# A change to a kernel

A Trainium2 kernel in Tile. Each change is traced through the code before it is run; then its result is given, and at the end why.

## The inputs

From the reference program:

~~~python
kernel_name = 'mk_recurrent_d1_jaxref_r2_9a3359'
_drawn_inputs = setup_inputs
def setup_inputs(seed: int=0):
    np.random.seed(seed)
    _w = jnp.asarray
    def _L0_attn_setup():
        import jax, jax.numpy as jnp
        import numpy as np
        D_MODEL = 512
        N_HEADS = 16
        D_K = D_MODEL // N_HEADS
        WINDOW = 256
        NEG_INF = -1e+30
        key = jax.random.key(seed)
        ks = jax.random.split(key, 9)
        d = D_MODEL
        scale = 0.02
        return {'x': jax.random.normal(ks[0], (1, 1024, d), dtype=jnp.float32), 'Wq': jax.random.normal(ks[1], (d, d), dtype=jnp.float32) * scale, 'bq': jax.random.normal(ks[2], (d,), dtype=jnp.float32) * scale, 'Wk': jax.random.normal(ks[3], (d, d), dtype=jnp.float32) * scale, 'bk': jax.random.normal(ks[4], (d,), dtype=jnp.float32) * scale, 'Wv': jax.random.normal(ks[5], (d, d), dtype=jnp.float32) * scale, 'bv': jax.random.normal(ks[6], (d,), dtype=jnp.float32) * scale, 'Wo': jax.random.normal(ks[7], (d, d), dtype=jnp.float32) * scale, 'bo': jax.random.normal(ks[8], (d,), dtype=jnp.float32) * scale}
    _L0_attn_in = _L0_attn_setup()
    def _L0_ffn_setup():
        import jax, jax.numpy as jnp
        import numpy as np
        MAX_VAL = 100.0
        key = jax.random.key(seed)
        k1, k2, k3 = jax.random.split(key, 3)
        B, S, D_IN, D_OUT = (4, 4096, 512, 512)
        x = jax.random.normal(k1, (B, S, D_IN), dtype=jnp.float32)
        weights = jax.random.normal(k2, (D_OUT, D_IN), dtype=jnp.float32)
        scale = jnp.ones((D_OUT,), dtype=jnp.float32)
        bias = jax.random.normal(k3, (D_OUT,), dtype=jnp.float32)
        return {'x': x, 'weights': weights, 'scale': scale, 'bias': bias}
    _L0_ffn_in = _L0_ffn_setup()
    _d = {'L0_attn_x': _L0_attn_in['x'], 'L0_attn_Wq': _L0_attn_in['Wq'], 'L0_attn_bq': _L0_attn_in['bq'], 'L0_attn_Wk': _L0_attn_in['Wk'], 'L0_attn_bk': _L0_attn_in['bk'], 'L0_attn_Wv': _L0_attn_in['Wv'], 'L0_attn_bv': _L0_attn_in['bv'], 'L0_attn_Wo': _L0_attn_in['Wo'], 'L0_attn_bo': _L0_attn_in['bo'], 'L0_ffn_weights': _L0_ffn_in['weights'], 'L0_ffn_scale': _L0_ffn_in['scale'], 'L0_ffn_bias': _L0_ffn_in['bias']}
    _x0 = _d['L0_attn_x']
    _d['L0_attn_x'] = jax.random.normal(jax.random.fold_in(jax.random.key(seed), 1), (8, 1024, 512), dtype=_x0.dtype)
    del _x0
    return _d
def setup_inputs(seed=0):
    import zlib
    import numpy as np
    out = dict(_drawn_inputs(seed))
    spreads = {'L0_ffn_scale': (1.0, 0.2)}
    factors = {'L0_attn_bq': 22.212, 'L0_attn_bk': 64.0, 'L0_ffn_bias': 3.253}
    for name, (base, spread) in spreads.items():
        noise = np.random.default_rng([zlib.crc32(name.encode()), seed]).standard_normal(out[name].shape)
        drawn = base * np.exp(spread * noise) if base else spread * noise
        out[name] = jnp.asarray(drawn.astype(out[name].dtype))
    for name, factor in factors.items():
        out[name] = (out[name] * factor).astype(out[name].dtype)
    return out
~~~

## The kernel

This version passes the check below.

~~~python
import math
from contextlib import ExitStack
import concourse.bass as bass
import concourse.tile as tile
from concourse import mybir
from concourse.masks import make_identity
from concourse._compat import with_exitstack
F32 = mybir.dt.float32
BF16 = mybir.dt.bfloat16
AF = mybir.ActivationFunctionType
ALU = mybir.AluOpType
AX = mybir.AxisListType
P = 128
B = 8
L = 1024
D = 512
H = 16
DK = D // H
WINDOW = 256
NT = L // P
NC = D // P
NH = P // DK
HALF = 512
EPS = 1e-5
MAX_VAL = 100.0
MASKED = -1e30
LOWEST = -3.0e38
SCALE = 1.0 / math.sqrt(DK)
NW = L // WINDOW
MT = P // NW
assert MT == 32 and DK == 32 and NW == 4
S_QUADS = [
    [(4, 0, 512)],
    [(5, 0, 512)],
    [(6, 0, 512)],
    [(7, 0, 512)],
    [(7, 512, 1024)],
    [(4, 512, 640), (6, 512, 896)],
    [(5, 512, 768), (1, 0, 256)],
    [(3, 0, 512)],
    [(0, 0, 128), (2, 0, 384)],
]
T_QUADS = [
    [(1, 0, 0)],
    [(1, 1, 0)],
    [(1, 2, 0)],
    [(1, 3, 0)],
    [(1, 4, 0)],
    [(1, 5, 128), (1, 7, 384)],
    [(1, 6, 256), (0, 2, 256)],
    [(0, 0, 0)],
    [(0, 1, 128), (0, 3, 384)],
]
NQ = len(T_QUADS)
assert NQ == len(S_QUADS)
FIRST = {1: 0, 0: 6}
LAST = {1: 6, 0: 8}
TOTAL = {1: 0, 0: 7}
@with_exitstack
def tile_gated_window_attention(
    ctx: ExitStack,
    tc: tile.TileContext,
    x: bass.AP,
    wq: bass.AP,
    bq: bass.AP,
    wk: bass.AP,
    bk: bass.AP,
    wv: bass.AP,
    bv: bass.AP,
    wo: bass.AP,
    bo: bass.AP,
    fw: bass.AP,
    fscale: bass.AP,
    fbias: bass.AP,
    out: bass.AP,
):
    nc = tc.nc
    PSUM = bass.MemoryType.PSUM
    def pool(name, bufs, **kw):
        return ctx.enter_context(tc.tile_pool(name=name, bufs=bufs, **kw))
    const = pool("const", 1)
    xpool = pool("xpool", 4)
    xres = pool("xres", 2)
    seq = pool("seq", 2)
    vpool = pool("vpool", 16)
    qk = pool("qk", 3)
    heads = pool("heads", 4)
    probs = pool("probs", 2)
    total = pool("total", 1)
    tmp = pool("tmp", 6)
    parts = pool("parts", 1)
    rows_p = pool("rows", 2)
    small = pool("small", 4)
    spill = pool("spill", 2, space=bass.MemoryType.DRAM)
    ps_q = pool("ps_q", 1, space=PSUM)
    ps_a = pool("ps_a", 2, space=PSUM)
    ps_t = pool("ps_t", 2, space=PSUM)
    def bank(name, dtype=F32, n=512):
        return ps_t.tile([P, n], dtype, tag="bank", name=name)
    def temp(name):
        return tmp.tile([P, D], F32, tag="tmp", name=name)
    def tokens(a, b, it):
        return a[b].rearrange("(w m) d -> m w d", w=NW)[it * MT : (it + 1) * MT]
    xt = {}
    def load_x(b, it):
        t = xpool.tile([P, D], F32, tag="x", name=f"x_{b}_{it}")
        nc.sync.dma_start(t, tokens(x, b, it))
        xt[b, it] = t
    for it in range(4):
        load_x(0, it)
    ident = const.tile([P, P], F32, name="ident")
    make_identity(nc, ident)
    identb = const.tile([P, P], BF16, name="identb")
    nc.vector.tensor_copy(identb, ident)
    neg_half = const.tile([P, 4], F32, name="neg_half")
    nc.gpsimd.memset(neg_half, -0.5)
    ones = const.tile([P, DK], F32, name="ones")
    nc.gpsimd.memset(ones, 1.0)
    neg1 = const.tile([P, P], BF16, name="neg1")
    nc.gpsimd.memset(neg1, -1.0)
    after = const.tile([P, P], BF16, name="after")
    place_of = const.tile([P, P], BF16, name="place_of")
    stage = const.tile([P, P], F32, name="stage")
    nc.gpsimd.memset(after, 0.0)
    nc.gpsimd.memset(stage, 0.0)
    for h in range(NH):
        nc.vector.tensor_copy(
            stage[h * MT : (h + 1) * MT, :].rearrange("r (m w) -> r m w", w=NW),
            ident[h * MT : (h + 1) * MT, h * MT : (h + 1) * MT].unsqueeze(2).to_broadcast([MT, MT, NW]),
        )
        rows = after[h * MT : (h + 1) * MT, :].rearrange("r (m w) -> r m w", w=NW)
        nc.gpsimd.affine_select(
            out=rows, in_=rows, compare_op=ALU.is_ge, fill=MASKED, base=0,
            pattern=[[-1, MT], [0, NW]], channel_multiplier=1,
        )
    nc.vector.tensor_copy(place_of, stage)
    bq_c = const.tile([P, NC], F32, name="bq_c")
    bk_c = const.tile([P, NC], F32, name="bk_c")
    bv_c = const.tile([P, NC], F32, name="bv_c")
    with nc.allow_non_contiguous_dma(reason="three 2 KiB bias vectors, once"):
        for t, src in ((bq_c, bq), (bk_c, bk), (bv_c, bv)):
            nc.scalar.dma_start(t, src.rearrange("(c p) -> p c", p=P))
    rows = {}
    for name, src in (("bo", bo), ("fscale", fscale), ("fbias", fbias)):
        t = const.tile([P, D], F32, name=f"{name}_r")
        nc.scalar.dma_start(t, src.partition_broadcast(P))
        rows[name] = t
    wT = {}
    copies = [0]
    def evacuate(dst, src):
        copies[0] += 1
        if copies[0] % 2:
            nc.vector.tensor_copy(dst, src)
        else:
            nc.scalar.copy(dst, src)
    staged = {}
    def fetch_weight(name, src, where, tag):
        st = where.tile([P, NC, D], F32, tag=tag, name=f"{name}_st")
        for half in range(2):
            nc.scalar.dma_start(
                st[:, half * 2 : half * 2 + 2, :],
                src[half * 2 * P : (half + 1) * 2 * P, :].rearrange("(o p) d -> p o d", p=P),
            )
        staged[name] = st
    def turn_weight(name):
        st = staged.pop(name)
        dst = const.tile([P, NC, D], BF16 if name == "fw" else F32, name=f"{name}T")
        for c in range(NC):
            ps = bank(f"{name}T_{c}")
            for o in range(NC):
                nc.tensor.transpose(
                    ps[:, o * P : (o + 1) * P], st[:, o, c * P : (c + 1) * P], ident
                )
            if name == "fw":
                sg = temp(f"sign_{c}")
                nc.vector.tensor_scalar(sg, ps, 0.0, 2.0, ALU.is_ge, ALU.mult)
                nc.vector.tensor_scalar(dst[:, c, :], sg, -1.0, None, ALU.add)
            elif name == "wo":
                nc.vector.tensor_scalar(dst[:, c, :], ps, 0.5, None, ALU.mult)
            else:
                evacuate(dst[:, c, :], ps)
        wT[name] = dst
    xnT = {}
    def norm_work(b, half):
        its = range(4 * half, 4 * half + 4)
        mv, rstd, xn = {}, {}, {}
        def stats(i, it):
            if i == 0:
                mv[0] = small.tile([P, 4, 2], F32, tag="mv", name=f"mv_{b}_{half}")
            st = small.tile([P, 6], F32, tag="st", name=f"st_{b}_{it}")
            nc.vector.bn_stats(st, xt[b, it])
            nc.vector.bn_aggr(mv[0][:, i, :], st)
        def scale():
            rstd[0] = small.tile([P, 4], F32, tag="rstd", name=f"rstd_{b}_{half}")
            nc.vector.tensor_scalar(rstd[0], mv[0][:, :, 1], EPS, None, ALU.add)
            nc.gpsimd.tensor_tensor(rstd[0], rstd[0], neg_half, ALU.pow)
        def normalise(i, it):
            xn[it] = temp(f"xn_{b}_{it}")
            nc.vector.tensor_scalar(
                xn[it], xt.pop((b, it)), mv[0][:, i, 0:1], rstd[0][:, i : i + 1],
                ALU.subtract, ALU.mult,
            )
        def turn(i, it):
            if (b, half) not in xnT:
                xnT[b, half] = seq.tile([P, NC, HALF], F32, tag="xnT", name=f"xnT_{b}_{half}")
            ps = bank(f"xnT_ps_{b}_{it}")
            x = xn.pop(it)
            for c in range(NC):
                nc.tensor.transpose(ps[:, c * P : (c + 1) * P], x[:, c * P : (c + 1) * P], ident)
            nc.scalar.copy(
                xnT[b, half][:, :, i * P : (i + 1) * P], ps.rearrange("p (c t) -> p c t", c=NC)
            )
        ahead = [(0, lambda i=i, it=it: stats(i, it)) for i, it in enumerate(its)]
        ahead.append((0, scale))
        then = [
            ((0, lambda i=i, it=it: normalise(i, it)), (0.5, lambda i=i, it=it: turn(i, it)))
            for i, it in enumerate(its)
        ]
        return ahead, then
    def xn_cols(b, it):
        return xnT[b, it // 4][:, :, (it % 4) * P : (it % 4 + 1) * P]
    vt, qt, kt, gd = {}, {}, {}, {}
    def product(name, pairs, cost, after):
        hold = []
        def chunk(i, n, pair):
            if i == 0:
                hold.append(bank(name))
            lhsT, rhs = pair()
            nc.tensor.matmul(hold[0], lhsT=lhsT, rhs=rhs, start=(i == 0), stop=(i == n - 1))
            if i == n - 1:
                after(hold[0])
        n = len(pairs)
        return [(cost, lambda i=i, pair=pair: chunk(i, n, pair)) for i, pair in enumerate(pairs)]
    def values_work(b, it):
        def after(ps):
            vt[b, it] = vpool.tile([P, D], F32, tag="v", name=f"v_{b}_{it}")
            nc.scalar.copy(vt[b, it], ps)
        return product(
            f"v_ps_{b}_{it}",
            [(lambda c=c: (xn_cols(b, it)[:, c, :], wT["wv"][:, c, :])) for c in range(NC)],
            0.86,
            after,
        )
    def heads_work(b, g, half, which):
        w, bias, into = {"q": ("wq", bq_c, qt), "k": ("wk", bk_c, kt)}[which]
        def after(ps):
            if (b, g) not in into:
                into[b, g] = qk.tile([P, L], F32, tag=which, name=f"{which}_{b}_{g}")
            nc.scalar.activation(
                into[b, g][:, half * HALF : (half + 1) * HALF], ps, AF.Identity,
                bias=bias[:, g : g + 1], scale=1.0,
            )
        return product(
            f"{which}_ps_{b}_{g}_{half}",
            [
                (lambda c=c: (wT[w][:, c, g * P : (g + 1) * P], xnT[b, half][:, c, :]))
                for c in range(NC)
            ],
            0.86,
            after,
        )
    def gate_work(b, it):
        part, y, t = {}, {}, {}
        def split(k):
            if k == 0:
                for i in range(3):
                    part[i] = parts.tile([P, NC, P], BF16, tag=f"x{i}", name=f"x{i}_{b}_{it}")
                part["rest"] = parts.tile([P, NC, P], F32, tag="rest", name=f"rest_{b}_{it}")
            src = xn_cols(b, it) if k == 0 else part["rest"]
            nc.vector.tensor_copy(part[k], src)
            nc.gpsimd.tensor_tensor(
                part["rest"] if k == 0 else part[2], src, part[k], ALU.subtract
            )
        def after(ps):
            y[0] = temp(f"y_{b}_{it}")
            nc.vector.tensor_tensor(y[0], ps, rows["fscale"], ALU.mult)
            nc.gpsimd.tensor_tensor(y[0], y[0], rows["fbias"], ALU.add)
        def squash():
            nc.vector.tensor_scalar(y[0], y[0], MAX_VAL, -MAX_VAL, ALU.min, ALU.max)
            t[0] = temp(f"t_{b}_{it}")
            nc.scalar.activation(t[0], y[0], AF.Tanh, scale=0.5)
        def finish():
            nc.vector.scalar_tensor_tensor(t[0], t[0], 1.0, y[0], ALU.add, ALU.mult)
            if b not in gd:
                gd[b] = spill.tile([NT, P, D], F32, tag="g", name=f"g_{b}")
            nc.sync.dma_start(gd[b][it], t[0])
        main = product(
            f"y_ps_{b}_{it}",
            [(lambda i=i, c=c: (part[i][:, c, :], wT["fw"][:, c, :])) for i in range(3) for c in range(NC)],
            0.22,
            after,
        )
        return [(0, lambda: split(0)), (0, lambda: split(1))], main, [(0, squash), (0, finish)]
    def gates_work(b, its):
        units = [gate_work(b, it) for it in its]
        work = []
        for i, (pre, main, post) in enumerate(units):
            if i == 0:
                work += [pre[0], (0.3, lambda: None), pre[1], (0.3, lambda: None)]
            behind = list(units[i - 1][2]) if i else []
            front = list(units[i + 1][0]) if i + 1 < len(units) else []
            for k, atom in enumerate(main):
                work.append(atom)
                if k == 3 and behind:
                    work.append(behind[0])
                if k == 9 and behind:
                    work.append(behind[1])
            work += front[:1] + [(0.3, lambda: None)] + front[1:] + [(0.3, lambda: None)]
        work += [(0.9, lambda: None), units[-1][2][0], (0.9, lambda: None), units[-1][2][1]]
        return work
    mt = const.tile([P, NT, P], BF16, name="mt")
    nc.gpsimd.memset(mt, 0.0)
    pm = const.tile([P, 2, NT, NH], F32, name="pm")
    nc.gpsimd.memset(pm, LOWEST)
    shift = {}
    def quad(name):
        return ps_q.tile([P, NH, 512], F32, tag="quad", name=name)
    def head_rows(h):
        return slice(h * DK, (h + 1) * DK)
    def maxima_quad(b, g, n):
        sc = quad(f"s_{b}_{g}_{n}")
        at = 0
        for i, lo, hi in S_QUADS[n]:
            own = lo <= i * P < hi
            w = hi - lo
            for h in range(NH):
                nc.tensor.matmul(
                    sc[:, h, at : at + w],
                    lhsT=qt[b, g][head_rows(h), i * P : (i + 1) * P],
                    rhs=kt[b, g][head_rows(h), lo:hi],
                    start=(at == 0),
                    stop=not own,
                    skip_group_check=True,
                )
            if own:
                for h in range(NH):
                    nc.tensor.matmul(
                        sc[:, h, at + w - P : at + w],
                        lhsT=place_of[head_rows(h), :],
                        rhs=after[head_rows(h), :],
                        start=False,
                        stop=True,
                        skip_group_check=True,
                    )
            at += w
        at = 0
        for i, lo, hi in S_QUADS[n]:
            w = hi - lo
            nc.vector.tensor_reduce(
                pm[:, 0 if lo == 0 else 1, i, :], sc[:, :, at : at + w], AX.X, ALU.max
            )
            at += w
    def shift_parts(half):
        its = slice(half * 4, half * 4 + 4)
        m = small.tile([P, 4, NH], F32, tag="m", name="m")
        nc.vector.tensor_tensor(m, pm[:, 0, its, :], pm[:, 1, its, :], ALU.max)
        piece = mt.rearrange("p i (h r) -> p i h r", h=NH)[:, its]
        nc.vector.tensor_copy(piece[:, :, :, 0], m)
        nc.vector.tensor_tensor(m, m, piece[:, :, :, 0], ALU.subtract)
        nc.vector.tensor_copy(piece[:, :, :, 1], m)
        nc.vector.tensor_tensor(piece[:, :, :, 2], m, piece[:, :, :, 1], ALU.subtract)
    def shift_rows(b, g, half):
        ps = bank(f"mT_ps_{b}_{g}_{half}", BF16)
        for i in range(4):
            nc.tensor.transpose(ps[:, i * P : (i + 1) * P], mt[:, half * 4 + i, :], identb)
        t = rows_p.tile([P, HALF], BF16, tag=f"shift{half}", name=f"shift_{b}_{g}_{half}")
        nc.scalar.copy(t, ps)
        shift[b, g, half] = t
    def segments(n):
        at, segs = 0, []
        for f, j, lo in T_QUADS[n]:
            segs.append((f, j, lo, HALF - lo, at))
            at += HALF - lo
        return segs, at
    pts = {}
    def probs_quad(b, g, n):
        segs, width = segments(n)
        sc = quad(f"t_{b}_{g}_{n}")
        for k, (f, j, lo, w, at) in enumerate(segs):
            q0 = f * HALF + lo
            for h in range(NH):
                nc.tensor.matmul(
                    sc[:, h, at : at + w],
                    lhsT=kt[b, g][head_rows(h), j * P : (j + 1) * P],
                    rhs=qt[b, g][head_rows(h), q0 : q0 + w],
                    start=(k == 0),
                    stop=False,
                    skip_group_check=True,
                )
        for f, j, lo, w, at in segs:
            if j * P >= f * HALF:
                for h in range(NH):
                    nc.tensor.matmul(
                        sc[:, h, at : at + P],
                        lhsT=after[head_rows(h), :],
                        rhs=place_of[head_rows(h), :],
                        start=False,
                        stop=False,
                        skip_group_check=True,
                    )
        for f, j, lo, w, at in segs:
            for h in range(NH):
                r = slice(h * DK, h * DK + 3)
                nc.tensor.matmul(
                    sc[:, h, at : at + w],
                    lhsT=neg1[r, :],
                    rhs=shift[b, g, f][r, lo : lo + w],
                    start=False,
                    stop=True,
                    skip_group_check=True,
                )
        into = [f for f in (0, 1) if TOTAL[f] == n]
        if into:
            pt = total.tile([P, NH, HALF], F32, tag=f"total{into[0]}", name=f"p_{b}_{g}_{n}")
        else:
            pt = probs.tile([P, NH, HALF], F32, tag="p", name=f"p_{b}_{g}_{n}")
        nc.scalar.activation(pt[:, :, :width], sc[:, :, :width], AF.Exp, scale=SCALE)
        pts[b, g, n] = pt
    av = {}
    aT = {}
    def attend_quad(b, g, n):
        segs, _ = segments(n)
        for k, (f, j, lo, w, at) in enumerate(segs):
            first = n == FIRST[f]
            if first:
                av[b, g, f] = ps_a.tile([P, HALF], F32, tag="av", name=f"av_{b}_{g}_{f}")
            for h in range(NH):
                nc.tensor.matmul(
                    av[b, g, f][head_rows(h), lo : lo + w],
                    lhsT=vt[b, j][:, g * P + h * DK : g * P + (h + 1) * DK],
                    rhs=pts[b, g, n][:, h, at : at + w],
                    start=first,
                    stop=(n == LAST[f] and all(s[0] != f for s in segs[k + 1 :])),
                    skip_group_check=True,
                )
    def add_probs(b, g, n):
        segs, _ = segments(n)
        for f, j, lo, w, at in segs:
            if n > TOTAL[f]:
                t = pts[b, g, TOTAL[f]][:, :, lo : lo + w]
                nc.gpsimd.tensor_tensor(t, t, pts[b, g, n][:, :, at : at + w], ALU.add)
        for f in (0, 1):
            if n == TOTAL[f]:
                for early in range(FIRST[f], n):
                    for f2, j, lo, w, at in segments(early)[0]:
                        if f2 == f:
                            t = pts[b, g, n][:, :, lo : lo + w]
                            nc.gpsimd.tensor_tensor(
                                t, t, pts[b, g, early][:, :, at : at + w], ALU.add
                            )
    inv = {}
    def sum_keys(b, g, f):
        ps = bank(f"sum_{b}_{g}_{f}")
        for h in range(NH):
            nc.tensor.matmul(
                ps[head_rows(h), :],
                lhsT=ones,
                rhs=pts[b, g, TOTAL[f]][:, h, :],
                start=True,
                stop=True,
                skip_group_check=True,
            )
        inv[b, g, f] = temp(f"r_{b}_{g}_{f}"), ps
    def invert(b, g, f, part):
        r, ps = inv[b, g, f]
        cols = slice(part * P, (part + 1) * P)
        nc.vector.reciprocal(r[:, cols], ps[:, cols])
    def normalise_heads(b, g, f):
        aT[b, g, f] = heads.tile([P, HALF], F32, tag=f"a{f}", name=f"aT_{b}_{g}_{f}")
        nc.vector.tensor_tensor(aT[b, g, f], av[b, g, f], inv[b, g, f][0], ALU.mult)
    back = {}
    def output_work(b, it):
        def fetch():
            g = xres.tile([P, D], F32, tag="gb", name=f"gb_{b}_{it}")
            nc.sync.dma_start(g, gd[b][it])
            xr = xres.tile([P, D], F32, tag="xb", name=f"xb_{b}_{it}")
            nc.sync.dma_start(xr, tokens(x, b, it))
            back[it] = g, xr
        def after(ps):
            gb, xr = back.pop(it)
            s = temp(f"s_{b}_{it}")
            nc.vector.tensor_tensor(s, ps, rows["bo"], ALU.add)
            nc.gpsimd.tensor_tensor(s, s, gb, ALU.mult)
            nc.gpsimd.tensor_tensor(s, s, xr, ALU.add)
            nc.sync.dma_start(tokens(out, b, it), s)
        main = product(
            f"o_ps_{b}_{it}",
            [
                (lambda g=g: (aT[b, g, it // 4][:, (it % 4) * P : (it % 4 + 1) * P], wT["wo"][:, g, :]))
                for g in range(NC)
            ],
            0.86,
            after,
        )
        return (0, fetch), main
    def outputs_work(b, its):
        units = [output_work(b, it) for it in its]
        work = [units[0][0]]
        for i, (_, main) in enumerate(units):
            if i + 1 < len(units):
                work.append(units[i + 1][0])
            work += main
        return work
    def loads(b, its):
        return [(0, lambda it=it: load_x(b, it)) for it in its]
    def mix(main, light):
        out, n = [], len(main)
        for i, atom in enumerate(main):
            lo, hi = i * len(light) // n, (i + 1) * len(light) // n
            out += light[lo:hi]
            out.append(atom)
        return out
    def flat(pairs):
        return [atom for pair in pairs for atom in pair]
    def qk_half(b, g, half):
        return heads_work(b, g, half, "q") + heads_work(b, g, half, "k")
    def beside(b, g):
        more = b + 1 < B
        if g == 0:
            work = qk_half(b, 2, 0) + qk_half(b, 2, 1)
            if b > 0:
                work = work[:8] + outputs_work(b - 1, (4, 5, 6, 7)) + work[8:]
                work += outputs_work(b - 1, (0, 1, 2, 3))
            else:
                work += gates_work(b, range(4))
            return work
        gates = list(range(4 if b == 0 else 0, NT))
        if not more:
            return {1: qk_half(b, 3, 0) + qk_half(b, 3, 1) + gates_work(b, gates[:2]),
                    2: gates_work(b, gates[2:5]), 3: gates_work(b, gates[5:])}[g]
        if g == 1:
            ahead, then = norm_work(b + 1, 0)
            first = [it for it in gates if it < 4]
            work = loads(b + 1, range(4)) + qk_half(b, 3, 0)
            work = mix(work + (gates_work(b, first) if first else []), ahead)
            rest = qk_half(b, 3, 1) + gates_work(b, [it for it in gates if it >= 4])
            return work + mix(rest, flat(then) + loads(b + 1, range(4, 8)))
        if g == 2:
            ahead, then = norm_work(b + 1, 1)
            v = [values_work(b + 1, it) for it in range(4)]
            work = v[0] + v[1] + qk_half(b + 1, 0, 0)
            return ahead + mix(work, flat(then)) + qk_half(b + 1, 0, 1) + v[2] + v[3]
        work = qk_half(b + 1, 1, 0) + qk_half(b + 1, 1, 1)
        for it in range(4, NT):
            work += values_work(b + 1, it)
        return work
    class Beside:
        def __init__(self, work):
            self.work = list(work)
            self.cost = sum(c for c, _ in self.work)
            self.spent = 0.0
        def fill(self, share):
            while self.work and self.spent + self.work[0][0] / 2 <= share * self.cost + 1e-9:
                c, fn = self.work.pop(0)
                self.spent += c
                fn()
        def finish(self):
            self.fill(2.0)
    ctx.enter_context(tc.manual_schedule())
    fetch_weight("wk", wk, probs, "p")
    fetch_weight("wq", wq, probs, "p")
    fetch_weight("wv", wv, total, "total1")
    fetch_weight("fw", fw, total, "total0")
    for half in range(2):
        ahead, then = norm_work(0, half)
        for _, fn in ahead + flat(then):
            fn()
        if half == 0:
            for it in range(4, NT):
                load_x(0, it)
            turn_weight("wk")
    turn_weight("wq")
    fetch_weight("wo", wo, probs, "p")
    for _, fn in heads_work(0, 0, 0, "k") + heads_work(0, 0, 1, "q"):
        fn()
    start = heads_work(0, 0, 1, "k") + heads_work(0, 0, 0, "q")
    start += [(1.8, lambda: turn_weight("wv"))]
    for it in range(NT):
        start += values_work(0, it)
        if it == 3:
            start += [(1.8, lambda: turn_weight("fw"))]
    start += qk_half(0, 1, 0) + qk_half(0, 1, 1)
    start += [(1.8, lambda: turn_weight("wo"))]
    start = Beside(start)
    for n in range(NQ):
        maxima_quad(0, 0, n)
        start.fill((n + 1) / NQ)
        if n == 6:
            shift_parts(1)
        if n == 7:
            shift_rows(0, 0, 1)
    shift_parts(0)
    start.finish()
    bvb = probs.tile([P, NC, P], F32, tag="p", name="bvb")
    nc.vector.tensor_copy(bvb, bv_c.unsqueeze(2).to_broadcast([P, NC, P]))
    ps = bank("bo_ps")
    for c in range(NC):
        nc.tensor.matmul(
            ps, lhsT=bvb[:, c, :], rhs=wT["wo"][:, c, :], start=(c == 0), stop=(c == NC - 1)
        )
    nc.vector.scalar_tensor_tensor(rows["bo"], rows["bo"], 0.5, ps, ALU.mult, ALU.add)
    steps = [(b, g, n) for b in range(B) for g in range(NC) for n in range(NQ)]
    side = None
    for s in range(len(steps) + 2):
        b, g, n = steps[s] if s < len(steps) else (B, 0, s - len(steps))
        live = s < len(steps)
        nxt = None if not live else (b, g + 1) if g + 1 < NC else (b + 1, 0)
        if nxt is not None and nxt[0] == B:
            nxt = None
        old = None if (b, g) == (0, 0) else (b, g - 1) if g else (b - 1, NC - 1)
        if live and n == 0:
            side = Beside(beside(b, g))
        if live:
            probs_quad(b, g, n)
        if n == LAST[1] + 2:
            sum_keys(b, g, 1)
            ending = (b, g, 1)
        elif n == 1 and old is not None:
            sum_keys(*old, 0)
            ending = (*old, 0)
        else:
            ending = None
        if n == 0 and live:
            shift_rows(b, g, 0)
        if n == LAST[1] + 1 and nxt is not None:
            shift_rows(*nxt, 1)
        if 0 < s <= len(steps):
            attend_quad(*steps[s - 1])
            add_probs(*steps[s - 1])
        if ending:
            invert(*ending, 0)
            invert(*ending, 1)
        if live:
            side.fill((n + 0.31) / NQ)
        if nxt is not None:
            maxima_quad(*nxt, n)
        if ending:
            invert(*ending, 2)
            invert(*ending, 3)
            normalise_heads(*ending)
        if nxt is not None and n == 6:
            shift_parts(1)
        if nxt is not None and n == 8:
            shift_parts(0)
        if live:
            if n == NQ - 1:
                side.finish()
            else:
                side.fill((n + 1) / NQ)
        if s >= len(steps):
            for _, fn in outputs_work(B - 1, (4, 5, 6, 7) if n == 0 else (0, 1, 2, 3)):
                fn()
_INS = [
    "L0_attn_x",
    "L0_attn_Wq",
    "L0_attn_bq",
    "L0_attn_Wk",
    "L0_attn_bk",
    "L0_attn_Wv",
    "L0_attn_bv",
    "L0_attn_Wo",
    "L0_attn_bo",
    "L0_ffn_weights",
    "L0_ffn_scale",
    "L0_ffn_bias",
]
_OUTS = [((B, L, D), "float32")]
def kernel(**inputs):
    import numpy as _np
    import concourse.bacc as _bacc
    import concourse.tile as _tile
    from concourse import mybir as _mybir
    from concourse.bass_utils import run_bass_kernel_spmd as _run
    nc = _bacc.Bacc("TRN2", target_bir_lowering=False, num_devices=1)
    arrays, args = {}, []
    for name in _INS:
        a = _np.ascontiguousarray(inputs[name])
        arrays[f"in_{name}_dram"] = a
        args.append(
            nc.dram_tensor(
                f"in_{name}_dram", a.shape, _mybir.dt.from_np(a.dtype), kind="ExternalInput"
            ).ap()
        )
    for i, (shape, dtype) in enumerate(_OUTS):
        dt = _mybir.dt.from_np(_np.dtype(dtype))
        args.append(nc.dram_tensor(f"out_{i}_dram", shape, dt, kind="ExternalOutput").ap())
    with _tile.TileContext(nc) as tc:
        tile_gated_window_attention(tc, *args)
    r = _run(nc, [arrays], core_ids=[0])
    got = tuple(r.results[0][f"out_{i}_dram"] for i in range(len(_OUTS)))
    return got[0]
~~~

## The check

Each version is built for the chip and then run in the instruction-level simulator with its race detector on. The run must end, and the outputs must be finite and agree with the reference within bounds. A version can fail by a data race, a semaphore race, a deadlock, NaN or inf, wrong values, a read of memory that it has not written, or a refusal by the build. The simulator fills memory that was never written with NaN and refuses most reads of bytes that still belong to an earlier tile. Tile gives a tile its slot at its first write; tiles of one tag take their slots in the order in which the code first writes them, while other ready work may be reordered; a deadlock over slots is found when the kernel is built.

## Change 1, to the kernel above

~~~diff
--- before.py
+++ after.py
@@ -183,7 +183,7 @@
     xnT = {}
     def norm_work(b, half):
         its = range(4 * half, 4 * half + 4)
-        mv, rstd, xn = {}, {}, {}
+        mv, rstd, shift_by, xn = {}, {}, {}, {}
         def stats(i, it):
             if i == 0:
                 mv[0] = small.tile([P, 4, 2], F32, tag="mv", name=f"mv_{b}_{half}")
@@ -194,11 +194,14 @@
             rstd[0] = small.tile([P, 4], F32, tag="rstd", name=f"rstd_{b}_{half}")
             nc.vector.tensor_scalar(rstd[0], mv[0][:, :, 1], EPS, None, ALU.add)
             nc.gpsimd.tensor_tensor(rstd[0], rstd[0], neg_half, ALU.pow)
+            shift_by[0] = small.tile([P, 4], F32, tag="nmr", name=f"nmr_{b}_{half}")
+            nc.gpsimd.tensor_tensor(shift_by[0], mv[0][:, :, 0], rstd[0], ALU.mult)
+            nc.gpsimd.tensor_scalar(shift_by[0], shift_by[0], -1.0, None, ALU.mult)
         def normalise(i, it):
             xn[it] = temp(f"xn_{b}_{it}")
-            nc.vector.tensor_scalar(
-                xn[it], xt.pop((b, it)), mv[0][:, i, 0:1], rstd[0][:, i : i + 1],
-                ALU.subtract, ALU.mult,
+            nc.scalar.activation(
+                xn[it], xt.pop((b, it)), AF.Identity,
+                bias=shift_by[0][:, i : i + 1], scale=rstd[0][:, i : i + 1],
             )
         def turn(i, it):
             if (b, half) not in xnT:
@@ -210,13 +213,12 @@
             nc.scalar.copy(
                 xnT[b, half][:, :, i * P : (i + 1) * P], ps.rearrange("p (c t) -> p c t", c=NC)
             )
-        ahead = [(0, lambda i=i, it=it: stats(i, it)) for i, it in enumerate(its)]
-        ahead.append((0, scale))
-        then = [
-            ((0, lambda i=i, it=it: normalise(i, it)), (0.5, lambda i=i, it=it: turn(i, it)))
-            for i, it in enumerate(its)
-        ]
-        return ahead, then
+        return (
+            [lambda i=i, it=it: stats(i, it) for i, it in enumerate(its)],
+            scale,
+            [lambda i=i, it=it: normalise(i, it) for i, it in enumerate(its)],
+            [lambda i=i, it=it: turn(i, it) for i, it in enumerate(its)],
+        )
     def xn_cols(b, it):
         return xnT[b, it // 4][:, :, (it % 4) * P : (it % 4 + 1) * P]
     vt, qt, kt, gd = {}, {}, {}, {}
@@ -264,10 +266,10 @@
         def split(k):
             if k == 0:
                 for i in range(3):
-                    part[i] = parts.tile([P, NC, P], BF16, tag=f"x{i}", name=f"x{i}_{b}_{it}")
+                    part[i] = parts.tile([P, NC, P], BF16, tag=f"x{i}", name=f"x{i}_{b}_{it}", bufs=2)
                 part["rest"] = parts.tile([P, NC, P], F32, tag="rest", name=f"rest_{b}_{it}")
             src = xn_cols(b, it) if k == 0 else part["rest"]
-            nc.vector.tensor_copy(part[k], src)
+            nc.scalar.copy(part[k], src)
             nc.gpsimd.tensor_tensor(
                 part["rest"] if k == 0 else part[2], src, part[k], ALU.subtract
             )
@@ -275,8 +277,8 @@
             y[0] = temp(f"y_{b}_{it}")
             nc.vector.tensor_tensor(y[0], ps, rows["fscale"], ALU.mult)
             nc.gpsimd.tensor_tensor(y[0], y[0], rows["fbias"], ALU.add)
+            nc.gpsimd.tensor_scalar(y[0], y[0], MAX_VAL, -MAX_VAL, ALU.min, ALU.max)
         def squash():
-            nc.vector.tensor_scalar(y[0], y[0], MAX_VAL, -MAX_VAL, ALU.min, ALU.max)
             t[0] = temp(f"t_{b}_{it}")
             nc.scalar.activation(t[0], y[0], AF.Tanh, scale=0.5)
         def finish():
@@ -290,24 +292,7 @@
             0.22,
             after,
         )
-        return [(0, lambda: split(0)), (0, lambda: split(1))], main, [(0, squash), (0, finish)]
-    def gates_work(b, its):
-        units = [gate_work(b, it) for it in its]
-        work = []
-        for i, (pre, main, post) in enumerate(units):
-            if i == 0:
-                work += [pre[0], (0.3, lambda: None), pre[1], (0.3, lambda: None)]
-            behind = list(units[i - 1][2]) if i else []
-            front = list(units[i + 1][0]) if i + 1 < len(units) else []
-            for k, atom in enumerate(main):
-                work.append(atom)
-                if k == 3 and behind:
-                    work.append(behind[0])
-                if k == 9 and behind:
-                    work.append(behind[1])
-            work += front[:1] + [(0.3, lambda: None)] + front[1:] + [(0.3, lambda: None)]
-        work += [(0.9, lambda: None), units[-1][2][0], (0.9, lambda: None), units[-1][2][1]]
-        return work
+        return lambda: split(0), lambda: split(1), main, squash, finish
     mt = const.tile([P, NT, P], BF16, name="mt")
     nc.gpsimd.memset(mt, 0.0)
     pm = const.tile([P, 2, NT, NH], F32, name="pm")
@@ -492,58 +477,93 @@
             0.86,
             after,
         )
-        return (0, fetch), main
-    def outputs_work(b, its):
-        units = [output_work(b, it) for it in its]
-        work = [units[0][0]]
-        for i, (_, main) in enumerate(units):
-            if i + 1 < len(units):
-                work.append(units[i + 1][0])
-            work += main
-        return work
-    def loads(b, its):
-        return [(0, lambda it=it: load_x(b, it)) for it in its]
-    def mix(main, light):
-        out, n = [], len(main)
-        for i, atom in enumerate(main):
-            lo, hi = i * len(light) // n, (i + 1) * len(light) // n
-            out += light[lo:hi]
-            out.append(atom)
-        return out
-    def flat(pairs):
-        return [atom for pair in pairs for atom in pair]
-    def qk_half(b, g, half):
-        return heads_work(b, g, half, "q") + heads_work(b, g, half, "k")
+        return fetch, main
+    class Block:
+        def __init__(self, at, main):
+            self.at, self.main, self.head, self.tail = at, main, [], []
+        def work(self):
+            return [(0, fn) for fn in self.head] + self.main + self.tail
+    blocks = []
+    def plan(b, g):
+        at, more = (b, g), b + 1 < B
+        def near(i, by):
+            return blocks[min(max(i + by, 0), len(blocks) - 1)]
+        def qk(bb, gg, half, *between):
+            for i, which in enumerate("qk"):
+                blocks.append(Block(at, heads_work(bb, gg, half, which)))
+                if between:
+                    between[i]()
+        def v(it):
+            blocks.append(Block(at, values_work(b + 1, it)))
+        def o(it):
+            fetch, main = output_work(b - 1, it)
+            blocks.append(Block(at, main))
+            blocks[-2].head.append(fetch)
+        def gate(bb, it):
+            pre0, pre1, main, squash, finish = gate_work(bb, it)
+            blocks.append(Block(at, main))
+            i = len(blocks) - 1
+            near(i, -3).head.append(pre0)
+            near(i, -1).head.append(pre1)
+            later.append((i + 2, squash))
+            later.append((i + 4, finish))
+        def norm(half, i):
+            stats, scale, normalise, turn = norm_work(b + 1, half)
+            for k in range(4):
+                near(i, -5 + k // 2).head.append(stats[k])
+            near(i, -3).head.append(scale)
+            for k in range(4):
+                near(i, -1 + k // 2).head.append(normalise[k])
+                near(i, k // 2).tail.append((0.5, turn[k]))
+        n0 = len(blocks)
+        if g == 0:
+            for half in range(2):
+                if b == 0:
+                    qk(b, 2, half, lambda: gate(0, 2 * half), lambda: gate(0, 2 * half + 1))
+                else:
+                    qk(b, 2, half)
+                    for it in range(4):
+                        o((1 - half) * 4 + it)
+            if more:
+                for it in range(4):
+                    blocks[-4 + it].head.append(lambda it=it: load_x(b + 1, it))
+        elif g == 1:
+            qk(b, 3, 0)
+            gate(b, 4)
+            qk(b, 3, 1, lambda: gate(b, 5), lambda: gate(b, 6) if more else None)
+            if more:
+                norm(0, n0 + 3)
+                v(0)
+                gate(b, 7)
+                v(1)
+                for it in range(4, NT):
+                    blocks[n0 + 5].tail.append((0, lambda it=it: load_x(b + 1, it)))
+        elif not more:
+            gate(b, g + 4)
+        elif g == 2:
+            v(2)
+            qk(b + 1, 0, 0)
+            v(3)
+            qk(b + 1, 0, 1)
+            v(4)
+            v(5)
+            norm(1, n0 + 2)
+        else:
+            for half in range(2):
+                qk(b + 1, 1, half, lambda: None, lambda: gate(b + 1, 2 * half))
+                v(6 + half)
+                gate(b + 1, 2 * half + 1)
+    later = []
+    for b in range(B):
+        for g in range(NC):
+            plan(b, g)
+    for i, fn in later:
+        if i < len(blocks):
+            blocks[i].head.append(fn)
+        else:
+            blocks[-1].tail.append((0, fn))
     def beside(b, g):
-        more = b + 1 < B
-        if g == 0:
-            work = qk_half(b, 2, 0) + qk_half(b, 2, 1)
-            if b > 0:
-                work = work[:8] + outputs_work(b - 1, (4, 5, 6, 7)) + work[8:]
-                work += outputs_work(b - 1, (0, 1, 2, 3))
-            else:
-                work += gates_work(b, range(4))
-            return work
-        gates = list(range(4 if b == 0 else 0, NT))
-        if not more:
-            return {1: qk_half(b, 3, 0) + qk_half(b, 3, 1) + gates_work(b, gates[:2]),
-                    2: gates_work(b, gates[2:5]), 3: gates_work(b, gates[5:])}[g]
-        if g == 1:
-            ahead, then = norm_work(b + 1, 0)
-            first = [it for it in gates if it < 4]
-            work = loads(b + 1, range(4)) + qk_half(b, 3, 0)
-            work = mix(work + (gates_work(b, first) if first else []), ahead)
-            rest = qk_half(b, 3, 1) + gates_work(b, [it for it in gates if it >= 4])
-            return work + mix(rest, flat(then) + loads(b + 1, range(4, 8)))
-        if g == 2:
-            ahead, then = norm_work(b + 1, 1)
-            v = [values_work(b + 1, it) for it in range(4)]
-            work = v[0] + v[1] + qk_half(b + 1, 0, 0)
-            return ahead + mix(work, flat(then)) + qk_half(b + 1, 0, 1) + v[2] + v[3]
-        work = qk_half(b + 1, 1, 0) + qk_half(b + 1, 1, 1)
-        for it in range(4, NT):
-            work += values_work(b + 1, it)
-        return work
+        return [atom for block in blocks if block.at == (b, g) for atom in block.work()]
     class Beside:
         def __init__(self, work):
             self.work = list(work)
@@ -562,9 +582,12 @@
     fetch_weight("wv", wv, total, "total1")
     fetch_weight("fw", fw, total, "total0")
     for half in range(2):
-        ahead, then = norm_work(0, half)
-        for _, fn in ahead + flat(then):
+        stats, scale, normalise, turn = norm_work(0, half)
+        for fn in stats + [scale]:
             fn()
+        for k in range(4):
+            normalise[k]()
+            turn[k]()
         if half == 0:
             for it in range(4, NT):
                 load_x(0, it)
@@ -579,7 +602,8 @@
         start += values_work(0, it)
         if it == 3:
             start += [(1.8, lambda: turn_weight("fw"))]
-    start += qk_half(0, 1, 0) + qk_half(0, 1, 1)
+    for half in range(2):
+        start += heads_work(0, 1, half, "q") + heads_work(0, 1, half, "k")
     start += [(1.8, lambda: turn_weight("wo"))]
     start = Beside(start)
     for n in range(NQ):
@@ -620,9 +644,9 @@
             ending = (*old, 0)
         else:
             ending = None
-        if n == 0 and live:
+        if n == 1 and live:
             shift_rows(b, g, 0)
-        if n == LAST[1] + 1 and nxt is not None:
+        if n == 8 and nxt is not None:
             shift_rows(*nxt, 1)
         if 0 < s <= len(steps):
             attend_quad(*steps[s - 1])
@@ -631,7 +655,7 @@
             invert(*ending, 0)
             invert(*ending, 1)
         if live:
-            side.fill((n + 0.31) / NQ)
+            side.fill((n + 0.27) / NQ)
         if nxt is not None:
             maxima_quad(*nxt, n)
         if ending:
@@ -648,8 +672,14 @@
             else:
                 side.fill((n + 1) / NQ)
         if s >= len(steps):
-            for _, fn in outputs_work(B - 1, (4, 5, 6, 7) if n == 0 else (0, 1, 2, 3)):
-                fn()
+            units = [output_work(B - 1, it) for it in ((4, 5, 6, 7) if n == 0 else (0, 1, 2, 3))]
+            for i, (fetch, main) in enumerate(units):
+                if i == 0:
+                    fetch()
+                if i < 3:
+                    units[i + 1][0]()
+                for _, fn in main:
+                    fn()
 _INS = [
     "L0_attn_x",
     "L0_attn_Wq",
~~~

### Trace

1. Hunks in order.
 - `norm_work`: adds `shift_by` (tag "nmr", pool small, 4 slots). Normalise moves to `nc.scalar.activation` with per-partition bias and scale. The function now returns four parts.
 - `split`: tags x0, x1, x2 get `bufs=2`; tag "rest" stays at one slot. The copy moves to ScalarE.
 - `after` in the gate: the clamp moves to `nc.gpsimd.tensor_scalar` on SBUF.
 - `gates_work`, `outputs_work`, `mix` and the rest are removed. `Block`, `plan`, `near` and `later` replace them.
 - Start-up: the same norm calls unpacked, and the same q/k products.
 - `shift_rows(b, g, 0)` moves from n=0 to n=1; `shift_rows(*nxt, 1)` moves from n=7 to n=8. Both use tag "bank" (ps_t, 2 slots).
 - Fill share 0.31 becomes 0.27. The tail outputs are unrolled.

2. Operands. The new bias is -mean·rstd and the scale is rstd, so Identity gives (x-mean)·rstd. The Trainium skill's ScalarE page allows `[128,1]` pointer operands for both. `shift_by[0]` is written whole by GpSimd before its reads, and `y[0]` is in SBUF when GpSimd clamps it, so the PSUM ban is not touched. The order add, clamp, tanh is kept. Values are unchanged.

3. Space, in bytes per partition. Does the growth still fit?
 - const: 2240 of small tiles, plus 64 padding, plus rows 6144, weights 4·8192+4096 = 36864, mt 2048, pm 256: 47616.
 - x 8192, xres 8192, seq 16384, v 32768, qk 24576, heads 16384, probs 16384, total 16384, tmp 12288, rows 4096: 155648.
 - parts: 3·2·1024 + 2048 = 8192.
 - small: 4·(32+32+32+64+32) = 768.
 - Sum 212224, against about 208 KiB (about 212,800). It fits with about 600 left.

4. The xnT slots (two). `xnT[b+1,0]` is first written by the turn in the tail of block n0+3 of g=1. The last readers of `xnT[b,0]` are the products of `qk(b, 3, 0)` at n0 and n0+1; gates 0..3 of b ran earlier. For `xnT[b+1,1]` the first write is the tail of n0+2 in g=2, after gates 4..7 and `qk(b,3,1)` of g=1. Values v0 and v1 at n0+7 and n0+9 follow the turns at n0+3 and n0+4. The order of these writes and reads is sound.

5. Shift rows in time. `shift[b,g,0]` is first needed by `probs_quad` n=6, and n=1 precedes it. `shift[nxt,1]` is made at n=8 and needed at the next n=0. `shift_parts(0)` rewrites mt half 0 at n=8, after its read at n=1. The data are in time, but both calls now share an iteration with `sum_keys`: n=1 for the old head's half 0, and n=8 through `if n == LAST[1] + 2`.

6. Can three "bank" tiles then be live in two slots? `sum_keys` holds one until `invert(*ending, 3)`, which stands after `maxima_quad`. `shift_rows` needs one. A product that `fill` left unfinished holds a third. The fill rule runs an atom while spent + c/2 <= share·cost, so the open products can be counted.
 - (0,0): blocks q, gate, k, gate, twice over; cost 4·3.44 + 4·2.64 = 24.32. At n=1 the previous fill is 1/9 = 2.702, which runs three atoms of q. That product is open, but `old` is None, so there is no sum: two banks. At n=8 the limit is 21.618; the last atom of k has 20.82 + 0.43 = 21.25 and runs; the next gate atom has 21.68 + 0.11 = 21.79 and does not. Nothing is open there.
 - (0,1): blocks q, k, g4, q, g5, k, g6, v0, g7, v1, with four turns of 0.5. Cost 6·3.44 + 4·2.64 + 2 = 33.2. At n=1 the limit 3.689 ends exactly after q: 2.58 + 0.43 runs, 3.44 + 0.43 does not. Closed.
 - (0,1) at n=8: the limit is 8/9·33.2 = 29.511. Gate 7 begins at 27.12. Its eleventh atom starts at 29.32 (29.43 with half its cost) and runs; the twelfth starts at 29.54, giving 29.65, and stops. Gate 7 is open with one matmul left.

7. Following that point. At (0,1), n=8, the y bank holds slot one and awaits its twelfth matmul in the later `side.fill`. `sum_keys(0, 1, 1)` takes slot two. `shift_rows(0, 2, 1)` then calls `bank(...)` and its transposes need a third.
 The y bank is freed only by the gate's `after`, following a TensorE matmul that stands behind these transposes. The sum bank is freed only by invert 3, which on VectorE stands behind the `tensor_reduce` of `maxima_quad`; that reduce waits for TensorE matmuls also behind the transposes. In code order, which `tc.manual_schedule()` suggests, this is a cycle. The old placement at n=7 had no sum bank beside it, and at n=0 no open side product, so two slots sufficed.

8. The "rest" slot (one). Each gate at block i puts `pre0` at i-3 and `pre1` at i-1. Spacing two keeps `pre1` of one gate ahead of `pre0` of the next: for b=0, g=0, gates at 1, 3, 5, 7, block 2 holds pre1 of gate 1 and then pre0 of gate 2. In g=3 the offsets 2, 4, 7, 9 also hold.
 The last batch is the exception. Counted from (7,1): q 0, k 1, g4 2, q 3, g5 4, k 5; then `gate(b, g + 4)` gives g6 at 6 and g7 at 7, spacing one.
 - Block 3 head: g5 pre1, g6 pre0 (writes rest_6).
 - Block 4 head: g7 pre0 (writes rest_7).
 - Block 5 head: g6 pre1 (reads rest_6).
 The GpSimd subtract writing rest_7 needs the only slot, whose release needs the GpSimd subtract of g6 `split(1)`, later on the same queue. The skill gives GpSimd a strict FIFO queue, so this is a second cycle whatever the other engines do, if code order is kept.

9. Remaining places. `spill`: `gd[b+1]` starts in g=3 of b, after the outputs of b-1 were read in g=0 of b. The values' 16 slots cover two batches. The `later` atoms follow their own main, at i+2 and i+4, or fall to the last block's tail. No finding there. What `manual_schedule` does inside is not shown; if it let ready work overtake, the cycles of steps 7 and 8 could dissolve.

10. Weighing. Operands, values and space close. Two slot cycles stand: the third bank at (0,1), n=8, met first, and the single "rest" slot in the last batch. Both follow from the printed order, and the build looks for such cycles. The forecast is a deadlock, reported when the kernel is built.

Verdict before the run: it deadlocks (chance of passing: 9 in 100).

### Result

The version deadlocked.

~~~text
DeadlockException: Deadlock detected!
Tile mT_ps_0_2_1_1691 (needed by I-1692, InstMatmult from kernel.py::350) is waiting for a slot of tag 'bank' of pool 'ps_t' (bufs=2); all of that tag's slots are held by sum_0_1_1_1685, y_ps_0_7_1646.
If the tiles on a line above must be live at the same time, raise bufs= for their tag or give some of them another tag.
  line 717, in kernel: with _tile.TileContext(nc) as tc:
~~~

## Trying a fix

Step 7 names this fault: `mT_ps_0_2_1_1691` is the third bank, beside `sum_0_1_1_1685` and the open `y_ps_0_7_1646`. At (1,0), n=1, the same slip meets `k` open after one matmul. Step 8's single "rest" slot also needs spacing.

~~~diff
--- before.py
+++ after.py
@@ -540,4 +540,5 @@
                     blocks[n0 + 5].tail.append((0, lambda it=it: load_x(b + 1, it)))
         elif not more:
+            blocks.append(Block(at, []))
             gate(b, g + 4)
         elif g == 2:
@@ -645,7 +646,7 @@
         else:
             ending = None
-        if n == 1 and live:
+        if n == 0 and live:
             shift_rows(b, g, 0)
-        if n == 8 and nxt is not None:
+        if n == LAST[1] + 1 and nxt is not None:
             shift_rows(*nxt, 1)
         if 0 < s <= len(steps):
~~~

At n=0 no side product is open and at n=7 no sum bank lives, so two banks suffice. The empty blocks put the last gates at 7 and 9: block 6 runs g6 `pre1` before g7 `pre0`, and the x tags hold two gates at most. No space is added. The remaining risk is the six "tmp" slots, where `normalise` can wait for a `finish` later in the code but on VectorE, and cycles in batches the build had not reached. Chance of passing: 84 in 100.

The patched version passed the check.

The pass confirms that with both `shift_rows` calls back at n=0 and n=7 two banks suffice throughout, and that the "tmp" waits do not deadlock; the patched version was not run on a chip. The patch cures the fault and gives up the change's later n=1 and n=8 placement. Calling `shift_rows` after `normalise_heads(*ending)` is another place, not run. The n=0 hunk and the empty blocks were not tested alone.

## Why change 1 failed

The deciding rule is in the code: `ps_t` gives tag "bank" two slots, and a slot is freed only after its tile's last use. A cycle arises when the last use of every tile that holds one of the tag's slots depends, directly or not, on the work that waits for a slot. The kernel before the change was protected by placement: its `shift_rows` calls stood at n=0 and at `n == LAST[1] + 1`, while `sum_keys` took its bank at n=1 and n=8.

On a chip. The build stops while the instructions are being ordered, so no program exists and nothing reaches a chip.

The trace in hindsight. Steps 6 and 7 decided it: the count of the open gate product, then the third bank. The result settles step 9's doubt for the bank tag: later work did not overtake the blocked transposes. Step 6 counted only (0,0) and (0,1); the try added (1,0), n=1. The "rest" cycle of step 8 was never reached. The patched version does not have it: the empty blocks put the last gates two blocks apart or more. Whether that cycle alone would have stopped the build was not run; step 8 rested it on code order being kept.

To carry over. When a call that takes a slot of a shared tag, in PSUM or SBUF, moves to another iteration, count at its new place every tile of that tag still open, including a product left unfinished by a fill limit, and compare with bufs. A count above bufs is a deadlock only where every holder's last use depends, directly or not, on the work that waits for the slot; otherwise it is only a wait.
